# A change to a kernel

A Trainium2 kernel in Tile for eight cores. Each change is traced through the code before it is run; then its result is given, and at the end why.

## The inputs

From the reference program:

~~~python
kernel_name = 'mk_vit_tower_d1_tok_img768_r4_c83518'
~~~

The reference program's inputs, by name, type and shape, before any split over the cores:

~~~text
x: bfloat16 [64, 3, 224, 224]
L0_tok_W: bfloat16 [192, 768]
L0_tok_b: bfloat16 [192]
L0_attn_wq: bfloat16 [192, 192]
L0_attn_bq: bfloat16 [192]
L0_attn_wk: bfloat16 [192, 192]
L0_attn_bk: bfloat16 [192]
L0_attn_wv: bfloat16 [192, 192]
L0_attn_bv: bfloat16 [192]
L0_attn_wo: bfloat16 [192, 192]
L0_attn_bo: bfloat16 [192]
L0_ffn_Wg: bfloat16 [192, 4]
L0_ffn_bg: bfloat16 [4]
L0_ffn_W1: bfloat16 [4, 192, 768]
L0_ffn_b1: bfloat16 [4, 768]
L0_ffn_W2: bfloat16 [4, 768, 192]
L0_ffn_b2: bfloat16 [4, 192]
~~~

## The kernel

This version passes the check below. Lines that stand in the diff are not repeated here, as marked.

~~~python
# ... lines 1 to 3 stand in the diff
from concourse import mybir
BF = mybir.dt.bfloat16
F32 = mybir.dt.float32
# ... lines 7 to 12 stand in the diff
E = 192
C = 96
NH = 12
HID = 768
NE = 4
EPS = 1e-5
def input_shard_spec():
    return {"x": (("core_a", "core_b", "hbm"), None, None, None)}
def _host_consts():
    frac = 2.0 * np.arange(4, dtype=np.float32) / 16.0
    ts = np.power(np.float32(10000.0), frac.astype(np.float32))
    pos = np.arange(T, dtype=np.float32)
    ang = pos[None, :] / ts[:, None]
    cos8 = np.concatenate([np.cos(ang), np.cos(ang)], 0)
    sin8 = np.concatenate([np.sin(ang), np.sin(ang)], 0)
    one8, zero8 = np.ones((8, T)), np.zeros((8, T))
    tq = np.concatenate([cos8, one8, sin8, zero8], 0)
    ta = np.concatenate([cos8, one8, cos8, zero8], 0)
    tb = np.concatenate([sin8, zero8, sin8, zero8], 0)
    tab = np.stack([np.tile(t, (4, 1)) for t in (tq, ta, tb)], 1).astype(np.float32)
    rope = [0, 1, 2, 3, 8, 9, 10, 11]
    nope = [4, 5, 6, 7, 12, 13, 14, 15]
    selq = np.zeros((E, 3 * 128), np.float32)
    sela = np.zeros((E, 3 * 128), np.float32)
    selb = np.zeros((E, 3 * 128), np.float32)
    for h in range(NH):
        base = (h // 4) * 128 + (h % 4) * 32
        for i, d in enumerate(rope):
            rot, sgn = (d + 8, -1.0) if d < 8 else (d - 8, 1.0)
            selq[h * 16 + d, base + i] = 0.25
            selq[h * 16 + rot, base + 16 + i] = 0.25 * sgn
            for o in (0, 16):
                sela[h * 16 + d, base + o + i] = 1.0
                selb[h * 16 + rot, base + o + i] = sgn
        for i, d in enumerate(nope):
            selq[h * 16 + d, base + 8 + i] = 0.25
            sela[h * 16 + d, base + 8 + i] = 1.0
    sel = np.stack([selq, sela, selb], 1).reshape(2, C, 3, 384).transpose(1, 0, 2, 3)
    cm = np.zeros((E, 194), np.float64)
    cen = np.eye(E) - 1.0 / E
    cm[:, 0:96] = cen[:, 0:96]
    cm[:, 96] = 1.0 / E
    cm[:, 97:193] = cen[:, 96:192]
    cm = cm.astype(np.float32).reshape(2, C, 194).transpose(1, 0, 2)
    res = np.zeros((97, 2, E), np.float32)
    for i in range(96):
        res[i, 0, i] = 1.0
        res[i, 1, 96 + i] = 1.0
    res[96, 0, :] = 1.0
    return tab, sel, cm, res
def kernel(tc, ins, outs):
    nc = tc.nc
    out = outs[0]
    tab_h, sel_h, cm_h, res_h = _host_consts()
    with tc.tile_pool(name="const", bufs=1) as cp, \
         tc.tile_pool(name="work", bufs=2) as wp, \
# ... lines 69 to 133 stand in the diff
            n = 0
            for cmx in (cmh, cml):
                for k in range(2):
                    nc.tensor.matmul(pb[0:97, ck, 0:1], cmx[:, k, 97 * ck:97 * ck + 97], bt[:, k:k + 1],
# ... lines 138 to 187 stand in the diff
                t = pp.tile(shape, dt, name=f"{name}{i}")
                if fill is not None:
# ... lines 190 to 313 stand in the diff
            nc.vector.tensor_reduce(out=mx[:], in_=lg[:], axis=mybir.AxisListType.X, op=ALU.max)
# ... lines 315 to 383 stand in the diff
def _bf_round(a):
    u = np.ascontiguousarray(a.astype(np.float32)).view(np.uint32)
    u = ((u + 0x7FFF + ((u >> 16) & 1)) >> 16) << 16
    return u.astype(np.uint32).view(np.float32)
~~~

## The check

Each version is built for the chip and then run in the instruction-level simulator with its race detector on. The run must end, and the outputs must be finite and agree with the reference within bounds. A version can fail by a data race, a semaphore race, a deadlock, NaN or inf, wrong values, a read of memory that it has not written, or a refusal by the build. The simulator fills memory that was never written with NaN and refuses most reads of bytes that still belong to an earlier tile. Tile gives a tile its slot at its first write; tiles of one tag take their slots in the order in which the code first writes them, while other ready work may be reordered; a deadlock over slots is found when the kernel is built.

## Change 1, to the kernel above

~~~diff
--- before.py
+++ after.py
@@ -1,3 +1,4 @@
+import ml_dtypes
 import numpy as np
 import concourse.bass as bass
 import concourse.tile as tile
@@ -7,6 +8,9 @@
 ACT = mybir.ActivationFunctionType
 ALU = mybir.AluOpType
 PSUM = bass.MemoryType.PSUM
+ZLIM = 70.0
+EXPSET = "natural_log_exp_and_others"
+MAN = {mybir.EngineType.PE, mybir.EngineType.Activation}
 NIMG = 8
 T = 196
 HT = 98
@@ -69,65 +73,92 @@
          tc.tile_pool(name="pers", bufs=1) as pp, \
          tc.tile_pool(name="ps_s", bufs=2, space=PSUM) as ps_s, \
          tc.tile_pool(name="ps_g", bufs=4, space=PSUM) as ps_g:
-        def const(arr, dt, name):
-            a = np.ascontiguousarray(arr.astype(np.float32))
+        def const(arr, dt, name, eng=None):
+            a = np.ascontiguousarray(arr.astype(np.float32 if dt == F32 else ml_dtypes.bfloat16))
             d = nc.inline_tensor(a)
             t = cp.tile(list(a.shape), dt, name=name)
-            nc.gpsimd.dma_start(t[:], d[:])
+            (eng or nc.sync).dma_start(t[:], d[:])
             return t
-        cm_lo_h = cm_h - _bf_round(cm_h)
-        cmh = const(_bf_round(cm_h), BF, "cmh")
-        cml = const(cm_lo_h, BF, "cml")
-        sel = const(sel_h, BF, "sel")
-        tab = const(tab_h, F32, "tab")
-        resm = const(res_h, BF, "resm")
-        onesm = cp.tile([C, 128], BF, name="onesm")
-        nc.vector.memset(onesm[:], 1.0 / E)
-        ones1 = cp.tile([1, HT], BF, name="ones1")
-        nc.vector.memset(ones1[:], 1.0)
-        epst = cp.tile([128, 1], F32, name="epst")
-        nc.vector.memset(epst[:], EPS)
         def ps2():
             return ps_s.tile([128, 4, 256], F32, name="p2")
         def ps1():
             return ps_g.tile([128, 2, 256], F32, name="p1")
-        def load(name, shape, src, eng=nc.sync):
-            t = cp.tile(shape, BF, name=name)
-            eng.dma_start(t[:], src)
-            return t
-        wt = cp.tile([C, 2, 1024], BF, name="wt")
-        nc.vector.memset(wt[:], 0.0)
-        nc.sync.dma_start(wt[:, :, 0:HID], ins["L0_tok_W"].rearrange("(k p) d -> p k d", p=C))
-        bt = load("bt", [C, 2], ins["L0_tok_b"].rearrange("(k p) -> p k", p=C), nc.gpsimd)
-        xsb = []
-        for b in range(4):
-            t = cp.tile([112, 14, 224], BF, name=f"x{b}")
-            for half, im in ((0, b), (64, b + 4)):
-                for c in range(3):
-                    src = ins["x"][im, c].rearrange("(h p) w -> p h w", p=16)
-                    eng = nc.sync if half == 0 else nc.scalar
-                    eng.dma_start(t[half + 16 * c:half + 16 * c + 16, :, :], src)
-            xsb.append(t)
-        def load_w(key):
+        wt = cp.tile([C, 2, HID], BF, name="wt")
+        nc.sync.dma_start(wt[:], ins["L0_tok_W"].rearrange("(k p) d -> p k d", p=C))
+        cmh = const(_bf_round(cm_h), BF, "cmh", nc.scalar)
+        cml = const(cm_h - _bf_round(cm_h), BF, "cml", nc.scalar)
+        xsb = {}
+        def load_x(im, e0, e1):
+            if im < 3:
+                t = cp.tile([C, 14, 224], BF, name=f"x{im}")
+            else:
+                t = xsb[im - 3]
+            for c in range(3):
+                src = ins["x"][im, c].rearrange("(h p) w -> p h w", p=16)
+                e0.dma_start(t[32 * c:32 * c + 32:2, :, :], src)
+                e1.dma_start(t[32 * c + 1:32 * c + 32:2, :, 0:216], src[:, :, 8:224])
+            xsb[im] = t
+        load_x(0, nc.sync, nc.scalar)
+        def load_w(key, eng):
             t = cp.tile([C, 2, 194], BF, name="w_" + key)
-            nc.sync.dma_start(t[:, :, 0:E], ins["L0_attn_w" + key].rearrange("(k p) d -> p k d", p=C))
+            eng.dma_start(t[:, :, 0:E], ins["L0_attn_w" + key].rearrange("(k p) d -> p k d", p=C))
             nc.gpsimd.dma_start(t[:, :, E:E + 1], ins["L0_attn_b" + key].rearrange("(k p o) -> p k o", p=C, o=1))
             return t
-        wq, wk, wv, wo = [load_w(k) for k in "qkvo"]
-        wtok = cp.tile([128, 16, 194], BF, name="wtok")
-        for p4 in range(4):
+        bt = cp.tile([C, 2], BF, name="bt")
+        nc.gpsimd.dma_start(bt[:], ins["L0_tok_b"].rearrange("(k p) -> p k", p=C))
+        wq = load_w("q", nc.sync)
+        wk = load_w("k", nc.scalar)
+        sel = const(sel_h, BF, "sel", nc.sync)
+        wv = load_w("v", nc.scalar)
+        resf = np.zeros((128, 2, E), np.float32)
+        resf[0:97] = res_h
+        resm = const(resf, BF, "resm", nc.scalar)
+        tab = const(tab_h, F32, "tab", nc.sync)
+        load_x(1, nc.sync, nc.scalar)
+        wo = load_w("o", nc.sync)
+        idn = const(np.eye(128, dtype=np.float32), BF, "idn", nc.sync)
+        ind_h = np.zeros((128, 1), np.float32)
+        ind_h[24::32] = 1.0
+        ind = const(ind_h, F32, "ind", nc.sync)
+        zhi = cp.tile([128, T], F32, name="zhi")
+        nc.vector.memset(zhi[:], 0.0)
+        zlo = cp.tile([128, T], F32, name="zlo")
+        nc.vector.memset(zlo[:], 0.0)
+        ones1 = cp.tile([128, 1], BF, name="ones1")
+        nc.vector.memset(ones1[:], 1.0)
+        onesm = cp.tile([C, C], BF, name="onesm")
+        nc.vector.memset(onesm[:], 1.0 / E)
+        ones32 = cp.tile([HT, 32], BF, name="ones32")
+        nc.vector.memset(ones32[:], 1.0)
+        epst = cp.tile([128, 1], F32, name="epst")
+        nc.vector.memset(epst[:], EPS)
+        w1 = cp.tile([128, 2, NE, HID], BF, name="w1")
+        nc.gpsimd.memset(w1[C:128].bitcast(F32), 0.0)
+        w2 = cp.tile([128, NE, 6, E], BF, name="w2")
+        load_x(2, nc.sync, nc.sync)
+        for e in range(NE):
+            nc.sync.dma_start(w1[0:C, :, e, :], ins["L0_ffn_W1"][e].rearrange("(k p) h -> p k h", p=C))
+            nc.sync.dma_start(w2[:, e, :, :], ins["L0_ffn_W2"][e].rearrange("(p k) c -> p k c", p=128))
+        nc.gpsimd.dma_start(w1[C:C + 1, 1, :, :], ins["L0_ffn_b1"].rearrange("(o e) h -> o e h", o=1))
+        b2 = cp.tile([128, E], BF, name="b2")
+        nc.gpsimd.memset(b2[:], 0.0)
+        nc.gpsimd.dma_start(b2[0:NE, :], ins["L0_ffn_b2"][:, :])
+        wg = cp.tile([128, 2, NE], BF, name="wg")
+        nc.gpsimd.memset(wg[:], 0.0)
+        nc.gpsimd.dma_start(wg[0:C, :, :], ins["L0_ffn_Wg"].rearrange("(k p) n -> p k n", p=C))
+        nc.gpsimd.dma_start(wg[C:C + 1, 1, :], ins["L0_ffn_bg"].rearrange("(o n) -> o n", o=1))
+        wtok = cp.tile([C, 8, 194], BF, name="wtok")
+        for p4 in range(2):
             pt = ps2()
             for i in range(4):
                 px = p4 * 4 + i
-                for rep in range(2):
-                    n = 0
-                    for cmx in (cmh, cml):
-                        for k in range(2):
-                            base = wt[:, k, :].rearrange("p (i j) -> p j i", j=16)[:, px, :]
-                            nc.tensor.matmul(pt[64 * rep:64 * rep + 64, i, 0:194], base, cmx[:, k, :],
-                                             start=(n == 0), stop=(n == 3))
-                            n += 1
-            nc.vector.tensor_copy(wtok[:, 4 * p4:4 * p4 + 4, :], pt[:, :, 0:194])
+                n = 0
+                for cmx in (cmh, cml):
+                    for k in range(2):
+                        base = wt[:, k, px::8]
+                        nc.tensor.matmul(pt[0:C, i, 0:194], base, cmx[:, k, :], start=(n == 0), stop=(n == 3))
+                        n += 1
+            nc.vector.tensor_copy(wtok[0:C, 4 * p4:4 * p4 + 4, :], pt[0:C, :, 0:194])
         btc = cp.tile([97, 2], F32, name="btc")
         pb = ps2()
         for ck in range(2):
@@ -138,50 +169,45 @@
                                      start=(n == 0), stop=(n == 3))
                     n += 1
         nc.vector.tensor_copy(btc[:], pb[0:97, 0:2, 0])
-        wqab = cp.tile([97, 2, 3, 384], BF, name="wqab")
-        for s in range(3):
-            w = wq if s == 0 else wk
+        wqab = cp.tile([128, 2, 3, 384], BF, name="wqab")
+        nc.vector.memset(wqab[C:128].bitcast(F32), 0.0)
+        wvt = cp.tile([128, 2, E], BF, name="wvt")
+        nc.vector.memset(wvt[C:128].bitcast(F32), 0.0)
+        wos = cp.tile([C, 2, 3, 4, 32], BF, name="wos")
+        nc.gpsimd.memset(wos[:].bitcast(F32), 0.0)
+        wot = cp.tile([128, 3, 194], BF, name="wot")
+        def prep_qkv():
+            for s in range(3):
+                w = wq if s == 0 else wk
+                for ci in range(2):
+                    m = C + ci
+                    pt = ps1()
+                    pf = pt[:].rearrange("p a b -> p (a b)")
+                    for k in range(2):
+                        nc.tensor.matmul(pf[0:m, 0:384], w[:, k, C * ci:C * ci + m], sel[:, k, s, :],
+                                         start=(k == 0), stop=(k == 1))
+                    nc.vector.tensor_copy(wqab[0:m, ci, s, :], pf[0:m, 0:384])
             for ci in range(2):
                 m = C + ci
-                pt = ps2()
+                pt = ps1()
                 for k in range(2):
-                    for hf in range(1):
-                        nc.tensor.matmul(pt[0:m, 0:2, :].rearrange("p a b -> p (a b)")[:, 0:384],
-                                         w[:, k, C * ci:C * ci + m], sel[:, k, s, :],
-                                         start=(k == 0), stop=(k == 1))
-                nc.vector.tensor_copy(wqab[0:m, ci, s, :], pt[0:m, 0:2, :].rearrange("p a b -> p (a b)")[:, 0:384])
-        wvt = cp.tile([97, 2, E], BF, name="wvt")
-        for ci in range(2):
-            m = C + ci
-            pt = ps2()
+                    nc.tensor.matmul(pt[0:m, 0, 0:E], wv[:, k, C * ci:C * ci + m], resm[0:C, k, :],
+                                     start=(k == 0), stop=(k == 1))
+                nc.vector.tensor_copy(wvt[0:m, ci, :], pt[0:m, 0, 0:E])
+        def prep_o():
             for k in range(2):
-                nc.tensor.matmul(pt[0:m, 0, 0:E], wv[:, k, C * ci:C * ci + m], resm[0:C, k, :],
-                                 start=(k == 0), stop=(k == 1))
-            nc.vector.tensor_copy(wvt[0:m, ci, :], pt[0:m, 0, 0:E])
-        wot = cp.tile([97, 2, 194], BF, name="wot")
-        for ci in range(2):
-            m = C + ci
-            pt = ps2()
-            n = 0
-            for cmx in (cmh, cml):
-                for k in range(2):
-                    nc.tensor.matmul(pt[0:m, 0, 0:194], wo[:, k, C * ci:C * ci + m], cmx[:, k, :],
-                                     start=(n == 0), stop=(n == 3))
-                    n += 1
-            nc.vector.tensor_copy(wot[0:m, ci, :], pt[0:m, 0, 0:194])
-        w1 = cp.tile([97, 2, NE, HID], BF, name="w1")
-        w2 = cp.tile([128, NE, 6, E], BF, name="w2")
-        for e in range(NE):
-            nc.sync.dma_start(w1[0:C, :, e, :], ins["L0_ffn_W1"][e].rearrange("(k p) h -> p k h", p=C))
-            nc.sync.dma_start(w2[:, e, :, :], ins["L0_ffn_W2"][e].rearrange("(p k) c -> p k c", p=128))
-        nc.gpsimd.dma_start(w1[C:C + 1, 1, :, :], ins["L0_ffn_b1"].rearrange("(o e) h -> o e h", o=1))
-        b2 = load("b2", [1, NE, E], ins["L0_ffn_b2"].rearrange("(o e) c -> o e c", o=1), nc.gpsimd)
-        wg = cp.tile([97, 2, NE], BF, name="wg")
-        wgf = cp.tile([97, 2, NE], F32, name="wgf")
-        nc.gpsimd.dma_start(wg[0:C, :, :], ins["L0_ffn_Wg"].rearrange("(k p) n -> p k n", p=C))
-        nc.gpsimd.dma_start(wg[C:C + 1, 1, :], ins["L0_ffn_bg"].rearrange("(o n) -> o n", o=1))
-        nc.vector.tensor_copy(wgf[0:C], wg[0:C])
-        nc.vector.tensor_copy(wgf[C:C + 1, 1, :], wg[C:C + 1, 1, :])
+                nc.vector.tensor_copy(wos[:, k, :, :, 0:16],
+                                      wo[:, k, 0:E].rearrange("p (g j d) -> p g j d", g=3, j=4))
+            nc.vector.tensor_copy(wos[:, :, 0, 0, 16:17], wo[:, :, E:E + 1])
+            for g in range(3):
+                pt = ps1()
+                n = 0
+                for cmx in (cmh, cml):
+                    for k in range(2):
+                        nc.tensor.matmul(pt[:, 0, 0:194], wos[:, k, g].rearrange("p j d -> p (j d)"), cmx[:, k, :],
+                                         start=(n == 0), stop=(n == 3))
+                        n += 1
+                nc.vector.tensor_copy(wot[:, g, :], pt[:, 0, 0:194])
         def ring(n, shape, name, fill=None, dt=BF):
             ts = []
             for i in range(n):
@@ -190,124 +216,205 @@
                     fill(t)
                 ts.append(t)
             return ts
-        hn = ring(3, [97, 2, T], "hn", lambda t: nc.vector.memset(t[C:C + 1], 1.0))
-        vt = ring(3, [HT, 2, NH, 17], "vt", lambda t: nc.vector.memset(t[:, :, :, 16:17], 1.0))
-        oTs = ring(2, [97, 2, T], "oT", lambda t: nc.vector.memset(t[C:C + 1], 1.0))
-        hn2f = ring(3, [97, 2, T], "hn2f", lambda t: nc.vector.memset(t[C:C + 1], 1.0), F32)
-        hn2 = ring(NIMG, [97, 2, T], "hn2_", lambda t: nc.vector.memset(t[C:C + 1], 1.0))
+        def pad0(t):
+            nc.vector.memset(t[C:128].bitcast(F32), 0.0)
+        def pad1(t):
+            nc.vector.memset(t[C:128].bitcast(F32), 0.0)
+            nc.vector.memset(t[C:C + 1, 1, :], 1.0)
+        def vfill(t):
+            nc.gpsimd.memset(t[:, :, :, 16:32], 0.0)
+            nc.gpsimd.memset(t[:, :, :, 16:17], 1.0)
+        hn = ring(2, [128, 2, T], "hn", pad1)
+        sqs = ring(3, [C, 2, T], "sq")
+        vt = ring(2, [HT, 2, NH, 32], "vt", vfill)
+        hn2 = ring(NIMG, [128, 2, T], "hn2_")
+        hn2l = ring(2, [128, 2, T], "hn2l", pad0)
         h1b = ring(NIMG, [97, 2, T], "h1b_")
-        def layernorm(src, dst):
-            sq = wp.tile([C, 2, T], BF, name="sq")
-            nc.gpsimd.tensor_tensor(out=sq[:], in0=src[0:C, :, :], in1=src[0:C, :, :], op=ALU.mult)
+        mkT = ring(2, [128, 2, HT], "mkT", lambda t: nc.gpsimd.memset(t[:], 0.0))
+        xcs = [pp.tile([97, 2, T], F32, name=f"xc{im}") for im in range(NIMG)]
+        cnt = {"sq": 0}
+        nc.scalar.preload_act_table_set(EXPSET)
+        def ln_a(src):
+            sq = sqs[cnt["sq"] % 3]
+            cnt["sq"] += 1
+            nc.gpsimd.tensor_tensor(out=sq[0:C], in0=src[0:C], in1=src[0:C], op=ALU.mult)
+            return sq
+        def ln_b(sq, src, dst):
             pv = ps1()
             for k in range(2):
-                nc.tensor.matmul(pv[0:C, 0, 0:T], onesm[:, 0:C], sq[:, k, :], start=(k == 0), stop=(k == 1))
+                nc.tensor.matmul(pv[0:C, 0, 0:T], onesm[:], sq[:, k, :], start=(k == 0), stop=(k == 1))
             ln = wp.tile([C, T], F32, name="ln")
             nc.scalar.activation(ln[:], pv[0:C, 0, 0:T], ACT.Ln, bias=epst[0:C, :])
             rs = wp.tile([C, T], F32, name="rs")
             nc.scalar.activation(rs[:], ln[:], ACT.Exp, scale=-0.5)
-            nc.vector.tensor_tensor(out=dst[0:C, :, :], in0=src[0:C, :, :],
-                                    in1=rs[:].unsqueeze(1).to_broadcast([C, 2, T]), op=ALU.mult)
-        nc.scalar.preload_act_table_set("natural_log_exp_and_others")
-        xcs = {}
-        st_ = {}
-        def patch(b):
-            pa, pb2 = ps1(), ps1()
-            for ck in range(2):
-                for px in range(16):
-                    for half, pt in ((0, pa), (64, pb2)):
-                        nc.tensor.matmul(pt[0:97, ck, 0:T],
-                                         wtok[half:half + 48, px, 97 * ck:97 * ck + 97],
-                                         xsb[b][half:half + 48, :, px::16],
-                                         start=(px == 0), stop=(px == 15))
-            for im, pt in ((b, pa), (b + 4, pb2)):
-                xc = wp.tile([97, 2, T], F32, name="xc", bufs=6)
-                for ck in range(2):
-                    nc.vector.tensor_scalar(out=xc[:, ck, :], in0=pt[0:97, ck, 0:T], scalar1=btc[:, ck:ck + 1],
-                                            scalar2=None, op0=ALU.add)
-                xcs[im] = xc
+            nc.vector.tensor_tensor(out=dst[0:C], in0=src[0:C], in1=rs[:].unsqueeze(1).to_broadcast([C, 2, T]),
+                                    op=ALU.mult)
+        st_ = {im: {} for im in range(NIMG)}
+        masks = [pp.tile([HT, 2, NE], F32, name=f"mk{im}") for im in range(NIMG)]
+        mkbs = [pp.tile([HT, 2, NE], BF, name=f"mkb{im}") for im in range(NIMG)]
+        mine = [pp.tile([HT, 2, E], BF, name=f"mine{im}") for im in range(NIMG)]
+        def patch(im):
+            cell = {}
+            def piece(ck, h):
+                def f():
+                    if ck == 0 and h == 0:
+                        cell["p"] = ps1()
+                    pt = cell["p"]
+                    for px in range(4 * h, 4 * h + 4):
+                        nc.tensor.matmul(pt[0:97, ck, 0:T], wtok[:, px, 97 * ck:97 * ck + 97],
+                                         xsb[im][:, :, px::16], start=(px == 0), stop=(px == 7))
+                    if ck == 1 and h == 1:
+                        for c2 in range(2):
+                            nc.vector.tensor_scalar(out=xcs[im][:, c2, :], in0=pt[0:97, c2, 0:T],
+                                                    scalar1=btc[:, c2:c2 + 1], scalar2=None, op0=ALU.add)
+                        st_[im]["sq1"] = ln_a(xcs[im])
+                return f
+            return [piece(ck, h) for ck in range(2) for h in range(2)]
         def mm2(outp, wfn, rfn):
             for ci in range(2):
-                m = C + ci
-                nc.tensor.matmul(outp, wfn(m, ci), rfn(m, ci), start=(ci == 0), stop=(ci == 1))
-        def qkv_ln(im, i):
-            h = hn[i % 3]
-            layernorm(xcs[im], h)
-            v = vt[i % 3]
+                nc.tensor.matmul(outp, wfn(ci), rfn(ci), start=(ci == 0), stop=(ci == 1))
+        def ln1(im):
+            h = hn[im % 2]
+            ln_b(st_[im]["sq1"], xcs[im], h)
+            st_[im].update(h=h, v=vt[im % 2], kq=[], pe=[])
+        def vproj(im):
+            h, v = st_[im]["h"], st_[im]["v"]
             pvv = ps1()
             for tt in range(2):
-                mm2(pvv[0:HT, tt, 0:E], lambda m, ci: h[0:m, ci, HT * tt:HT * tt + HT], lambda m, ci: wvt[0:m, ci, :])
+                mm2(pvv[0:HT, tt, 0:E], lambda ci: h[:, ci, HT * tt:HT * tt + HT], lambda ci: wvt[:, ci, :])
             nc.vector.tensor_copy(v[:, :, :, 0:16], pvv[0:HT, 0:2, 0:E].rearrange("p a (h d) -> p a h d", d=16))
-            st_[im] = dict(h=h, v=v, kq=[])
-        def qkv_g(im, g):
+        def qk(im, g):
             h = st_[im]["h"]
             pt, pt2 = ps1(), ps1()
-            qab = wp.tile([128, 3, T], BF, name="qab", bufs=8)
+            qab = wp.tile([128, 3, T], BF, name="qab", bufs=6)
             for s in range(3):
                 dst = pt[:, s, 0:T] if s < 2 else pt2[:, 0, 0:T]
-                mm2(dst, lambda m, ci: wqab[0:m, ci, s, 128 * g:128 * g + 128], lambda m, ci: h[0:m, ci, :])
+                mm2(dst, lambda ci: wqab[:, ci, s, 128 * g:128 * g + 128], lambda ci: h[:, ci, :])
             nc.vector.tensor_tensor(out=qab[:, 0:2, :], in0=pt[:, :, 0:T], in1=tab[:, 0:2, :], op=ALU.mult)
             nc.vector.tensor_tensor(out=qab[:, 2, :], in0=pt2[:, 0, 0:T], in1=tab[:, 2, :], op=ALU.mult)
-            kk = wp.tile([128, T], BF, name="kk", bufs=8)
+            kk = wp.tile([128, T], BF, name="kk", bufs=6)
             nc.gpsimd.tensor_tensor(out=kk[:], in0=qab[:, 1, :], in1=qab[:, 2, :], op=ALU.add)
             st_[im]["kq"].append((qab, kk))
-        def attn_g(im, g):
-            sd = st_[im]
-            v = sd["v"]
-            if g == 0:
-                sd["po"] = ps_g.tile([128, 512], F32, name="p1")
-            pof = sd["po"][0:HT, 0:408].rearrange("p (a h d) -> p a h d", a=2, h=NH)
-            qab, kk = sd["kq"][g]
+        def scores(im, g):
+            qab, kk = st_[im]["kq"][g]
+            sts = [ps2(), ps2()]
+            for kc in range(2):
+                for j in range(4):
+                    nc.tensor.matmul(sts[j // 2][0:HT, 2 * (j % 2) + kc, 0:T],
+                                     kk[32 * j:32 * j + 32, HT * kc:HT * kc + HT],
+                                     qab[32 * j:32 * j + 32, 0, :], start=True, stop=True,
+                                     tile_position=(32 * j, 0))
+            pes = []
             for jp in range(2):
-                st = ps2()
-                for kc in range(2):
+                pe = wp.tile([HT, 4, T], BF, name="pe", bufs=6)
+                nc.scalar.activation(pe[:], sts[jp][0:HT, :, 0:T], ACT.Exp)
+                pes.append(pe)
+            st_[im]["pe"].append(pes)
+        def subtract_max(im, g):
+            qab, kk = st_[im]["kq"][g]
+            mrow = wp.tile([HT, 2, 128], BF, name="mrow", bufs=1)
+            nc.vector.memset(mrow[:], 0.0)
+            for jp in range(2):
+                stt = ps2()
+                for qt in range(2):
                     for j2 in range(2):
                         j = 2 * jp + j2
-                        nc.tensor.matmul(st[0:HT, 2 * j2 + kc, 0:T],
-                                         kk[32 * j:32 * j + 32, HT * kc:HT * kc + HT],
-                                         qab[32 * j:32 * j + 32, 0, :], start=True, stop=True,
+                        nc.tensor.matmul(stt[0:HT, 2 * j2 + qt, 0:T],
+                                         qab[32 * j:32 * j + 32, 0, HT * qt:HT * qt + HT],
+                                         kk[32 * j:32 * j + 32, :], start=True, stop=True,
                                          tile_position=(32 * j, 0))
-                pe = wp.tile([HT, 4, T], BF, name="pe", bufs=4)
-                nc.scalar.activation(pe[:], st[0:HT, :, 0:T], ACT.Exp)
+                mc = wp.tile([HT, 4], F32, name="mc", bufs=1)
+                nc.vector.tensor_reduce(out=mc[:], in_=stt[0:HT, :, 0:T], axis=mybir.AxisListType.X, op=ALU.max)
                 for j2 in range(2):
-                    hd = 4 * g + 2 * jp + j2
+                    col = 32 * (2 * jp + j2) + 24
                     for qt in range(2):
-                        for kc in range(2):
-                            nc.tensor.matmul(pof[:, qt, hd, :],
-                                             pe[:, 2 * j2 + kc, HT * qt:HT * qt + HT], v[:, kc, hd, :],
-                                             start=(kc == 0), stop=(kc == 1))
-            sd["pof"] = pof
-        def attn_out(im, i):
-            pof = st_[im]["pof"]
-            rz = wp.tile([HT, 2, NH], F32, name="rz")
-            nc.vector.reciprocal(rz[:], pof[:, :, :, 16])
-            on = wp.tile([HT, 2, NH, 16], BF, name="on")
-            nc.vector.tensor_tensor(out=on[:], in0=pof[:, :, :, 0:16],
-                                    in1=rz[:].unsqueeze(3).to_broadcast([HT, 2, NH, 16]), op=ALU.mult)
-            pT = ps_g.tile([128, 4, 256], BF, name="p1")
-            onf = on[:].rearrange("p a h d -> p a (h d)")
-            for ci in range(2):
-                for qt in range(2):
-                    nc.tensor.transpose(pT[0:C, ci, HT * qt:HT * qt + HT], onf[:, qt, C * ci:C * ci + C],
-                                        idn[0:HT, 0:HT])
-            oT = oTs[i % 2]
-            nc.vector.tensor_copy(oT[0:C, :, :], pT[0:C, 0:2, 0:T])
+                        nc.vector.tensor_scalar(out=mrow[:, qt, col:col + 1],
+                                                in0=mc[:, 2 * j2 + qt:2 * j2 + qt + 1], scalar1=-1.0,
+                                                scalar2=None, op0=ALU.mult)
+            for qt in range(2):
+                pm = ps1()
+                nc.tensor.matmul(pm[:, 0, 0:HT], mrow[:, qt, :], idn[0:HT, 0:HT], start=True, stop=True)
+                qs = qab[:, 0, HT * qt:HT * qt + HT]
+                nc.vector.tensor_tensor(out=qs, in0=qs, in1=pm[:, 0, 0:HT], op=ALU.add)
+            nc.vector.tensor_scalar(out=kk[:], in0=kk[:], scalar1=ind[:, 0:1], scalar2=None, op0=ALU.add)
+        def range_flag():
+            zm = wp.tile([128, 2], F32, name="zm", bufs=1)
+            nc.vector.tensor_reduce(out=zm[:, 0:1], in_=zhi[:], axis=mybir.AxisListType.X, op=ALU.max)
+            nc.vector.tensor_reduce(out=zm[:, 1:2], in_=zlo[:], axis=mybir.AxisListType.X, op=ALU.min)
+            zb = wp.tile([128, 2], F32, name="zb", bufs=1)
+            nc.vector.tensor_scalar(out=zb[:, 0:1], in0=zm[:, 0:1], scalar1=ZLIM, scalar2=None, op0=ALU.is_le)
+            nc.vector.tensor_scalar(out=zb[:, 1:2], in0=zm[:, 1:2], scalar1=-ZLIM, scalar2=None, op0=ALU.is_ge)
+            zo = wp.tile([128, 1], BF, name="zo", bufs=1)
+            nc.vector.tensor_tensor(out=zo[:], in0=zb[:, 0:1], in1=zb[:, 1:2], op=ALU.mult)
+            pz = ps1()
+            nc.tensor.matmul(pz[0:1, 0, 0:1], zo[:], ones1[:], start=True, stop=True)
+            zi = wp.tile([1, 1], mybir.dt.int32, name="zi", bufs=1)
+            nc.vector.tensor_copy(zi[:], pz[0:1, 0, 0:1])
+            return nc.values_load(zi[0:1, 0:1], min_val=0, max_val=128)
+        def redo(im):
+            st_[im].pop("on", None)
+            st_[im]["sq1"] = ln_a(xcs[im])
+            ln1(im)
+            vproj(im)
+            for g in range(3):
+                qk(im, g)
+                subtract_max(im, g)
+                scores(im, g)
+                av(im, g)
+            oproj(im)
+            ln2(im)
+            gate(im)
+        def av(im, g):
+            sd = st_[im]
+            v, pes = sd["v"], sd["pe"][g]
+            po = ps1()
+            for kc in range(2):
+                for j in range(4):
+                    nc.tensor.matmul(po[32 * j:32 * j + 32, 0, 0:T], v[:, kc, 4 * g + j, :],
+                                     pes[j // 2][:, 2 * (j % 2) + kc, :], start=(kc == 0), stop=(kc == 1),
+                                     tile_position=(0, 32 * j))
+            for kc in range(2):
+                for j in range(4):
+                    nc.tensor.matmul(po[32 * j:32 * j + 32, 1, 0:T], ones32[:],
+                                     pes[j // 2][:, 2 * (j % 2) + kc, :], start=(kc == 0), stop=(kc == 1),
+                                     tile_position=(0, 32 * j))
+            lz = wp.tile([128, T], F32, name="lz", bufs=3)
+            nc.scalar.activation(lz[:], po[:, 1, 0:T], ACT.Ln)
+            rz = wp.tile([128, T], F32, name="rz", bufs=3)
+            nc.scalar.activation(rz[:], lz[:], ACT.Exp, scale=-1.0)
+            on = wp.tile([128, T], BF, name="on", bufs=6)
+            nc.vector.tensor_tensor(out=on[:], in0=po[:, 0, 0:T], in1=rz[:], op=ALU.mult)
+            sd.setdefault("on", []).append(on)
+            nc.vector.tensor_tensor(out=zhi[:], in0=lz[:], in1=zhi[:], op=ALU.max)
+            nc.vector.tensor_tensor(out=zlo[:], in0=lz[:], in1=zlo[:], op=ALU.min)
+        def oproj(im):
+            sd = st_[im]
             pp2 = ps1()
             for ck in range(2):
-                mm2(pp2[0:97, ck, 0:T], lambda m, ci: wot[0:m, ci, 97 * ck:97 * ck + 97], lambda m, ci: oT[0:m, ci, :])
-            h1 = wp.tile([97, 2, T], F32, name="h1", bufs=3)
+                for g in range(3):
+                    nc.tensor.matmul(pp2[0:97, ck, 0:T], wot[:, g, 97 * ck:97 * ck + 97], sd["on"][g][:],
+                                     start=(g == 0), stop=(g == 2))
+            h1 = wp.tile([97, 2, T], F32, name="h1", bufs=2)
             nc.vector.tensor_tensor(out=h1[:], in0=pp2[0:97, 0:2, 0:T], in1=xcs[im][:], op=ALU.add)
+            sd["h1"] = h1
+            sd["sq2"] = ln_a(h1)
             nc.gpsimd.tensor_copy(h1b[im][:], h1[:])
-            f = hn2f[i % 3]
-            layernorm(h1, f)
-            nc.gpsimd.tensor_copy(hn2[im][0:C], f[0:C])
-            gate(im, f)
-        idn = const(np.eye(128, dtype=np.float32), BF, "idn")
-        masks = {}
-        def gate(im, f):
+        def ln2(im):
+            sd = st_[im]
+            f = wp.tile([C, 2, T], F32, name="hn2f", bufs=2)
+            ln_b(sd["sq2"], sd["h1"], f)
+            nc.gpsimd.tensor_copy(hn2[im][0:C], f[:])
+            lo = hn2l[im % 2]
+            nc.gpsimd.tensor_tensor(out=lo[0:C], in0=f[:], in1=hn2[im][0:C], op=ALU.subtract)
+        def gate(im):
             pg = ps1()
             for tt in range(2):
-                mm2(pg[0:HT, tt, 0:NE], lambda m, ci: f[0:m, ci, tt::2], lambda m, ci: wgf[0:m, ci, :])
+                n = 0
+                for src in (hn2[im], hn2l[im % 2]):
+                    for ci in range(2):
+                        nc.tensor.matmul(pg[0:HT, tt, 0:NE], src[:, ci, tt::2], wg[:, ci, :],
+                                         start=(n == 0), stop=(n == 3))
+                        n += 1
             lg = wp.tile([HT, 2, NE], F32, name="lg")
             nc.vector.tensor_copy(lg[:], pg[0:HT, 0:2, 0:NE])
             mx = wp.tile([HT, 2], F32, name="mx")
@@ -315,69 +422,144 @@
             eq = wp.tile([HT, 2, NE], F32, name="eq")
             nc.vector.tensor_tensor(out=eq[:], in0=lg[:], in1=mx[:].unsqueeze(2).to_broadcast([HT, 2, NE]),
                                     op=ALU.is_ge)
-            mk = pp.tile([HT, 2, NE], F32, name=f"mk{im}")
+            mk = masks[im]
+            mkb = mkbs[im]
             free = wp.tile([HT, 2], F32, name="free")
-            nc.vector.memset(free[:], 1.0)
+            nc.gpsimd.memset(free[:], 1.0)
             for e in range(NE):
-                nc.vector.tensor_tensor(out=mk[:, :, e], in0=eq[:, :, e], in1=free[:], op=ALU.mult)
+                nc.gpsimd.tensor_tensor(out=mk[:, :, e], in0=eq[:, :, e], in1=free[:], op=ALU.mult)
                 if e < NE - 1:
-                    nc.vector.tensor_tensor(out=free[:], in0=free[:], in1=mk[:, :, e], op=ALU.subtract)
-            masks[im] = mk
-        mine = {}
-        def ffn(im):
-            acc = wp.tile([HT, 2, E], F32, name="acc")
+                    nc.gpsimd.tensor_tensor(out=free[:], in0=free[:], in1=mk[:, :, e], op=ALU.subtract)
+            nc.gpsimd.tensor_copy(mkb[:], mk[:])
+            st_[im]["mkb"] = mkb
+        def prologue_ffn(im):
+            mkb = st_[im]["mkb"]
+            mt_ = mkT[im % 2]
+            pm = ps_g.tile([128, 2, 512], BF, name="p1")
+            for tt in range(2):
+                nc.tensor.transpose(pm[0:NE, tt, 0:HT], mkb[:, tt, :], idn[0:HT, 0:HT])
+            nc.vector.tensor_copy(mt_[0:NE], pm[0:NE, :, 0:HT])
+            st_[im]["mt"] = mt_
+        def resid(im):
             pr = ps1()
             for tt in range(2):
                 for ci in range(2):
-                    nc.tensor.matmul(pr[0:HT, tt, 0:E], h1b[im][:, ci, tt::2], resm[:, ci, :],
-                                     start=(ci == 0), stop=(ci == 1))
+                    nc.tensor.matmul(pr[0:HT, tt, 0:E], h1b[im][:, ci, tt::2], resm[0:97, ci, :],
+                                     start=(ci == 0), stop=False)
+                nc.tensor.matmul(pr[0:HT, tt, 0:E], st_[im]["mt"][:, tt, :], b2[:], start=False, stop=True)
+            acc = wp.tile([HT, 2, E], F32, name="acc")
             nc.vector.tensor_copy(acc[:], pr[0:HT, 0:2, 0:E])
-            mt = pp.tile([HT, 2, E], BF, name=f"mine{im}")
-            mine[im] = mt
-            for e in range(NE):
-                gt = wp.tile([128, 6, T], BF, name="gt", bufs=3)
-                for hc in range(2):
-                    pt = ps2()
-                    for q in range(3):
-                        cc = 3 * hc + q
-                        mm2(pt[:, q, 0:T], lambda m, ci: w1[0:m, ci, e, cc::6], lambda m, ci: hn2[im][0:m, ci, :])
-                    nc.scalar.activation(gt[:, 3 * hc:3 * hc + 3, :], pt[:, 0:3, 0:T], ACT.Gelu)
-                py = ps1()
-                for tt in range(2):
-                    for cc in range(6):
-                        nc.tensor.matmul(py[0:HT, tt, 0:E], gt[:, cc, tt::2], w2[:, e, cc, :],
-                                         start=(cc == 0), stop=False)
-                    nc.tensor.matmul(py[0:HT, tt, 0:E], ones1[:, :], b2[:, e, :], start=False, stop=True)
-                for tt in range(2):
-                    dst = mt[:, tt, :] if e == NE - 1 else acc[:, tt, :]
-                    nc.vector.scalar_tensor_tensor(out=dst, in0=py[0:HT, tt, 0:E], scalar=masks[im][:, tt, e:e + 1],
-                                                   in1=acc[:, tt, :], op0=ALU.mult, op1=ALU.add)
-        seq = [0, 4, 1, 5, 2, 6, 3, 7]
-        patch(0)
-        qkv_ln(0, 0)
-        for g in range(3):
-            qkv_g(0, g)
-        for i, im in enumerate(seq):
-            if i % 2 == 0 and i // 2 + 1 < 4:
-                patch(i // 2 + 1)
-            nxt = seq[i + 1] if i + 1 < 8 else None
-            if nxt is not None:
-                qkv_ln(nxt, i + 1)
+            st_[im]["acc"] = acc
+        def w1_half(im, e, hc, again=False):
+            if hc == 0 and not (again and e in st_[im].get("gt", {})):
+                gt = wp.tile([128, 6, T], BF, name="gt", bufs=4)
+                st_[im].setdefault("gt", {})[e] = gt
+            gt = st_[im]["gt"][e]
+            pt = ps2()
+            for q in range(3):
+                ccx = 3 * hc + q
+                mm2(pt[:, q, 0:T], lambda ci: w1[:, ci, e, ccx::6], lambda ci: hn2[im][:, ci, :])
+            nc.scalar.activation(gt[:, 3 * hc:3 * hc + 3, :], pt[:, 0:3, 0:T], ACT.Gelu)
+        def w2_piece(im, e, tt):
+            sd = st_[im]
+            gt = sd["gt"][e]
+            if tt == 0:
+                sd["py"] = ps1()
+            py = sd["py"]
+            for ccx in range(6):
+                nc.tensor.matmul(py[0:HT, tt, 0:E], gt[:, ccx, tt::2], w2[:, e, ccx, :],
+                                 start=(ccx == 0), stop=(ccx == 5))
+            dst = mine[im][:, tt, :] if e == NE - 1 else sd["acc"][:, tt, :]
+            nc.vector.scalar_tensor_tensor(out=dst, in0=py[0:HT, tt, 0:E], scalar=masks[im][:, tt, e:e + 1],
+                                           in1=sd["acc"][:, tt, :], op0=ALU.mult, op1=ALU.add)
+        def w2_list(im):
+            if im < 0:
+                return []
+            L = [lambda e=e, tt=tt: w2_piece(im, e, tt) for e in range(NE) for tt in range(2)]
+            return [lambda: prologue_ffn(im)] + L[0:0] + [lambda: resid(im)] + L
+        def w1_list(im, again=False):
+            return [lambda n=n: w1_half(im, n // 2, n % 2, again) for n in range(8)]
+        def slot(i):
+            fill = w2_list(i - 2)
+            pat = patch(i + 2) if i + 2 < NIMG else []
+            nx = i + 1 if i + 1 < NIMG else None
+            def take(L, n):
+                for _ in range(min(n, len(L))):
+                    L.pop(0)()
+            scores(i, 0)
+            if nx is not None:
+                ln1(nx)
+            take(fill, 3)
+            scores(i, 1)
+            take(fill, 1)
+            if nx is not None:
+                vproj(nx)
+            av(i, 0)
+            if nx is not None:
+                qk(nx, 0)
+            scores(i, 2)
+            take(fill, 1)
+            av(i, 1)
+            if nx is not None:
+                qk(nx, 1)
+            take(fill, 1)
+            av(i, 2)
+            if nx is not None:
+                qk(nx, 2)
+            take(fill, 2)
+            oproj(i)
+            take(fill, 9)
+            take(pat, 9)
+            ln2(i)
+        def phase_b(i, gate_im):
+            for n in range(8):
+                if i >= 0:
+                    w1_half(i, n // 2, n % 2)
+                if n == 3 and gate_im is not None:
+                    gate(gate_im)
+        every = [pp.tile([HT, 8, 2 * E], BF, name=f"every{im}") for im in range(NIMG)]
+        with tc.manual_schedule(engines=MAN):
+            for f in patch(0):
+                f()
+            prep_qkv()
+            ln1(0)
+            vproj(0)
             for g in range(3):
-                attn_g(im, g)
-                if nxt is not None:
-                    qkv_g(nxt, g)
-            attn_out(im, i)
-        for im in seq:
-            ffn(im)
-        every = [pp.tile([HT, 8, 2 * E], BF, name=f"every{im}") for im in range(NIMG)]
+                qk(0, g)
+            prep_o()
+            for f in patch(1):
+                f()
+            for i in range(NIMG):
+                if i + 3 < NIMG:
+                    load_x(i + 3, nc.sync, nc.sync)
+                pad1(hn2[i])
+                slot(i)
+                phase_b(i - 1, i)
+                if 0 < i < NIMG - 1:
+                    nc.scalar.preload_act_table_set(EXPSET)
+            okf = range_flag()
+        with tc.If(okf < 128):
+            for im in range(NIMG):
+                redo(im)
+                if im < NIMG - 2:
+                    st_[im]["gt"] = st_[NIMG - 2]["gt"]
+                    for f in w1_list(im, True) + w2_list(im):
+                        f()
+            for f in w1_list(NIMG - 2, True):
+                f()
+        with tc.manual_schedule(engines=MAN):
+            for f in w2_list(NIMG - 2):
+                f()
+            phase_b(NIMG - 1, None)
+            for f in w2_list(NIMG - 1):
+                f()
         with tc.collective(replica_groups=[list(range(8))], shared_outs=[e[:] for e in every], sems=8) as cc:
-            for k, im in enumerate(seq):
+            for im in range(NIMG):
                 cc.remote_dma_broadcast_einops(every[im][:], mine[im][:].rearrange("p a c -> p (a c)"),
-                                               remote_sem=cc.sems[k], repeat="R p f -> S p R f")
-            for k, im in enumerate(seq):
-                cc.wait_inc(cc.sems[k], 16, acquire=[every[im][:]])
-        for im in seq:
+                                               remote_sem=cc.sems[im], repeat="R p f -> S p R f")
+            for im in range(NIMG):
+                cc.wait_inc(cc.sems[im], 16, acquire=[every[im][:]])
+        for im in range(NIMG):
             nc.sync.dma_start(
                 out=out.rearrange("(r b) (p a) c -> b p r (a c)", r=8, a=2)[im],
                 in_=every[im][:])
~~~

### Trace

1. Hunks in order.
 - Header: `ml_dtypes`, `ZLIM`, `EXPSET`, `MAN`.
 - Setup: bf16 constants by HWDGE, `wt` at 768 columns, x tiles as 96 partitions in three rotating buffers, `w1`/`b2`/`wg` padded to 128 rows, `wtok` with 8 entries.
 - Prep: `wqab`, `wvt`, `wos`, `wot` padded; p1 instead of p2.
 - Rings: `hn`, `sq`, `vt`, `hn2`, `hn2l`, `mkT`, persistent `xc`, masks, `mine`.
 - Attention: transposed AV with `tile_position=(0, 32 * j)`, 1/Z by Ln and Exp, range flag, `redo`.
 - Gate and FFN: hi/lo bf16 logits, `b2` through a mask matmul, `gt` bufs=4.
 - Driver: `slot`, `phase_b`, `tc.If`, two manual schedules, collective in image order.

2. x layout. The second DMA writes `t[32 * c + 1:32 * c + 32:2, :, 0:216]`, so columns 216..223 of odd partitions are never written. Are they read? `xsb[im][:, :, px::16]` has px 0..7 and 14 columns: the last is 7+208=215. The unwritten bytes stay unread. Partition 32c+2h+s, column px mod 16 is pixel 8s+px; `wt[:, k, px::8]` column m is 8m+px = 256c+16h+8s+px. The indices agree, and 768/8 = 96 rows.

3. x reuse. At i=0, `load_x(3)` overwrites tile 0; patch(0) was written before the loop. At i=4, `load_x(7)` overwrites the tile of image 4, whose patch ran in slot(2). patch(3) runs in slot(1), after its load. The tile is the same object, so Tile orders the write after the reads.

4. Padded rows. Do K=128 matmuls meet NaN? `hn`: `pad1` covers 96..127, `ln_b` covers 0..95. `wqab[C:128]` is zeroed, and row 96 of ci=1 comes from m=97. `wvt` is the same. `wot` receives all 128 rows because `wos` is zeroed and has 4*32 columns. `hn2` has no ring fill, yet `pad1(hn2[i])` precedes slot(i). `hn2l` has `pad0`; `wg`, `b2`, `mkT` are fully memset; `w1[C:128]` is memset and its bias row follows. Column 193 of the w tiles is unwritten, but the reads end at 96+97-1=192. All operands are written.

5. PSUM size: p2 is 4*256*4 = 4096 bytes, two banks by two slots; p1 is 2048 bytes by four slots. The total is eight banks. `ps_g.tile([128, 2, 512], BF)` is also 2048 bytes.

6. SBUF, in bytes per partition.
 - cp: wt 3072, cm 1552, x 18816, w 3104, sel 4608, resm 768, tab 2352, z tiles 1568, w1 12288, w2 9216, wtok 3104, wqab 4608, wvt+wos+wot 3468, small ones about 934. The sum is 69458.
 - pp: hn 1568, sq 2352, vt 3072, hn2 6272, hn2l 1568, h1b 6272, mkT 784, xc 12544, masks 512, mine 6144, every 49152. The sum is 90240.
 - wp: ln+rs 3136, qab 7056, kk 2352, pe 9408, lz+rz 4704, on 2352, h1+hn2f 6272, acc 3072, gt 9408, small ones about 928. The sum is 48688.
 The total is 208386, and rounding each tile to 32 bytes adds about 1340, giving about 209730. The Trainium skill's SBUF page gives about 208 KiB usable, 212992. About 3.2 KB remains, thin but positive.

7. Scores and row tiles. The PSUM page warns that two row tiles in one bank collide. `sts[j // 2][0:HT, 2 * (j % 2) + kc, 0:T]`: j=0 uses indices 0,1 (first bank of sts0), j=1 uses 2,3 (second bank), and j=2,3 likewise in sts1. Each row tile has its own bank. `subtract_max` uses `2 * j2 + qt`, which is also one bank per j2.

8. AV. Four column tiles write one bank at quadrants 32j. The same page allows different column tiles in one bank on disjoint partitions. Does the start of the `ones32` group clear unfinished bits? Column group 0 finishes kc=1 for all j before `po[..., 1, ...]` starts, and matmuls complete in program order. No partial sum is lost. `vfill` gives column 16 the value 1 and 17..31 zero, so row 16 of `on` is 1, which carries the bias put in `wos[:, :, 0, 0, 16:17]`. `lz` reads 128 partitions, all written by the four quadrants.

9. Other accumulation groups. Patch: ck=0 ends at px=7 before ck=1 starts. `resid`: three matmuls per tt, one start and one stop, then the next tt. `gate`: four matmuls per tt with n counted 0..3. `prep_qkv` writes 384 fp32, inside one bank. No two groups in one bank are open together.

10. p1 slots under manual PE order. In slot(i) the first `take(fill, 3)` runs prologue, resid and w2(0,0), leaving py held. scores(i,1) uses p2 only, then w2(0,1) closes it. Middle: w2(1,0) holds py, av(i,1) takes one, qk(nx,1) takes two: four slots in all. Then w2(1,1) needs none. Earlier po and pt slots are freed by ACT `lz` and DVE reads, whose inputs precede in PE order. No cycle appears. Does patch hold its slot? Its four pieces run together in `take(pat, 9)`.

11. Work slots. `pe` bufs=6: scores 0 and 1 hold four, scores 2 comes after av 0. `qab` bufs=6: three for i and three for nx. `gt` bufs=4: phase_b(i-1) after slot(i) writes four; slot(i+1) consumes all in `w2_list(i-1)` before phase_b(i) writes again. `on` bufs=6 has three per image. p2: each pair in `scores` is freed by the two Exp of the same call, in the same order on PE and ACT.

12. sq ring of three: sq1_0, sq1_1, sq2_0, then sq1_2 in slot 0 overwrites the first after ln1(0); sq2_1 overwrites sq1_1 after ln1(1); sq1_3 overwrites sq2_0 after ln2(0). Every reader stands earlier in the code.

13. Flag and If. `zo` is one per partition when in range, and 128 ones sum to 128, so `okf < 128` is false for lnZ within `ZLIM`. If taken: the gt tiles of image 6 are reused because `again and e in ...` skips allocation, and `w1_list(NIMG - 2, True)` recomputes image 6. After the If, `w2_list(6)` reads persistent masks, h1b and those gt tiles; `phase_b(7)` then allocates new ones. The state names exist on both paths.

14. Numerics. Logits from hi+lo bf16 keep about 16 bits, so an argmax flip needs nearly tied gates; few tokens qualify. `b2` times a 0/1 mask equals the former masked sum. Gelu order `ccx::6` matches `(p k) c`. Tables: the ScalarE page says a back-end pass loads a set before any activation that needs one, so the missing preload at i=7 is harmless.

15. Engine rules. GpSimd touches only SBUF (`sq`, `kk`, `mk`, `hn2`, memsets). Memset slices start at partition 96. HWDGE constants are now bf16 in DRAM, so no cast is made on sync or scalar; the casting GpSimd path is no longer needed. The partition step of 2 sits in dim 0 of a DMA, not of a compute operand.

16. Collective. `cc.sems[im]` is signalled and waited for the same im, eight of each, with `every[im]` acquired. Only the image order changes.

17. Weighing. No certain fault was found. The riskiest new access is the partially filled x tile, closed by `xsb[im][:, :, px::16]` with px at most 7. Remaining risks are the thin SBUF margin and slot behaviour around the manual schedule and the If, which no printed line decides. The forecast is a pass.

Verdict before the run: it passes the check (chance of passing: 75 in 100).

### Result

The version passed the check.

## Why change 1 passed

A near version deadlocked:

~~~text
concourse.bass_interp.DeadlockException: Deadlock detected!
Tile mrow_3808 (needed by I-3809, InstMemset from kernel.py::313) is waiting for a slot of tag 'mrow' (without tag= or offset=, a tile's tag is its name) of pool 'work' (bufs=1); all of that tag's slots are held by mrow_3726.
Tile gt_3557 (needed by I-3565, InstActivation from kernel.py::454) is waiting for a slot of tag 'gt' (without tag= or offset=, a tile's tag is its name) of pool 'work' (bufs=4); all of that tag's slots are held by gt_3130, gt_3147, gt_3190, gt_3207.
[cut]
~~~

From that version to this one (the hunks that bear on the fault; 7 others are left out):

~~~diff
--- before.py
+++ after.py
@@ -470,6 +478,6 @@
             L = [lambda e=e, tt=tt: w2_piece(im, e, tt) for e in range(NE) for tt in range(2)]
             return [lambda: prologue_ffn(im)] + L[0:0] + [lambda: resid(im)] + L
-        def w1_list(im):
-            return [lambda n=n: w1_half(im, n // 2, n % 2) for n in range(8)]
+        def w1_list(im, again=False):
+            return [lambda n=n: w1_half(im, n // 2, n % 2, again) for n in range(8)]
         def slot(i):
             fill = w2_list(i - 2)
@@ -535,8 +543,9 @@
                 redo(im)
                 if im < NIMG - 2:
-                    for f in w1_list(im) + w2_list(im):
+                    st_[im]["gt"] = st_[NIMG - 2]["gt"]
+                    for f in w1_list(im, True) + w2_list(im):
                         f()
-            for n in range(8):
-                w1_half(NIMG - 2, n // 2, n % 2, again=True)
+            for f in w1_list(NIMG - 2, True):
+                f()
         with tc.manual_schedule(engines=MAN):
             for f in w2_list(NIMG - 2):
~~~

The easiest place to break is the slow path in `with tc.If(okf < 128):`. Before it, `phase_b` for image 6 fills four `gt` tiles. `w2_list(NIMG - 2)` reads them after the If, and `gt` has `bufs=4`, so no slot is free inside the arm.

The guard is `st_[im]["gt"] = st_[NIMG - 2]["gt"]` with `w1_list(im, True)`. In `w1_half`, `again and e in st_[im].get("gt", {})` is then true, and images 0 to 5 overwrite the four tiles already held. `w1_list(NIMG - 2, True)` afterwards restores image 6's values for the reader.

The near version called `w1_list(im)` without the flag, so image 0 asked for a fifth `gt`. Its message says so: `gt_3557` waits while `gt_3130`, `gt_3147`, `gt_3190` and `gt_3207` hold all slots. Those four are likely image 6's; their last reader stands after the If. The `mrow_3808` wait is likely a consequence: `mrow_3726` belongs to later redo work that is held up by the blocked activation.

The rule fits the message and the code: a held slot returns only after the tile's last access, read or write, here the read in `w2_list(NIMG - 2)`. Tile found the cycle while building, so the near version gives no program. The build schedules the arm even if the flag never takes it.

On a chip. No chip run of this version is shown, and a pass in the simulator leaves that open.

The trace in hindsight. The forecast was right. Step 13 decided it: it names `again and e in ...` as what skips allocation and sees image 6 recomputed.

Step 17 is false in "which no printed line decides": that `w1_half` test and the shared `gt` dictionary decide the slots at the If.

Step 6 mixes raw sizes with two entries that are already rounded up to 32 bytes a tile. "masks 512" is 8*(32+16) = 384, and "small ones about 928" is 710 in `wp`. The raw total is 208040 rather than 208386, and the rounding adds 1688 to it rather than 1340. The rounded total of about 209730 stands, under 212992.

Step 15 says too much in "HWDGE constants are now bf16 in DRAM": `tab` and `ind` are built with `F32` and stay float32. Its conclusion holds, since their tiles are float32 too and no cast is made.

The result settles the doubts about space and about slots around the manual schedules and the If. Taking the slow path is not shown by the run.

To carry over. When a conditional arm is written between a tile's filling and its last read, count the slots of that tag still held across the arm, and check that the arm either has enough free slots or reuses those tiles and rebuilds what later code reads.
